# A change to a kernel

A Trainium2 kernel in Tile. Each change is traced through the code before it is run; then its result is given, and at the end why.

## The inputs

From the reference program:

~~~python
kernel_name = 'mk_flamingo_gated_d2_seqx_r4_c6ae40'
~~~

The reference program's inputs, by name, type and shape:

~~~text
x: float32 [16, 128, 512]
ctx_512: float32 [16, 128, 128]
g_xattn: float32 [2]
g_ffn: float32 [2]
L0_xattn_Wq: float32 [2048, 512]
L0_xattn_w_kc_q: float32 [16, 128, 384]
L0_xattn_w_kc_kv: float32 [16, 128, 128]
L0_xattn_W_qr: float32 [16, 384, 64]
L0_xattn_W_kr: float32 [16, 128, 64]
L0_xattn_Wo: float32 [512, 2048]
L0_ffn_Wr: float32 [512, 8]
L0_ffn_br: float32 [8]
L0_ffn_W1: float32 [512, 2048]
L0_ffn_b1: float32 [2048]
L0_ffn_W2: float32 [2048, 512]
L0_ffn_b2: float32 [512]
L0_ffn_A1: float32 [8, 16, 512]
L0_ffn_B1: float32 [8, 2048, 16]
L0_ffn_A2: float32 [8, 16, 2048]
L0_ffn_B2: float32 [8, 512, 16]
L1_xattn_Wq: float32 [512, 512]
L1_xattn_Wkv_expand: float32 [1024, 128]
L1_xattn_Wout: float32 [512, 512]
L1_ffn_U: float32 [8, 512, 64]
L1_ffn_V: float32 [8, 64, 512]
L1_ffn_W1: float32 [512, 512]
L1_ffn_b1: float32 [512]
L1_ffn_W2: float32 [512, 8]
L1_ffn_b2: float32 [8]
~~~

## The kernel

This version passes the check below. Parts that the changes do not touch are left out, as marked.

~~~python
from contextlib import ExitStack
import concourse.bass as bass
import concourse.tile as tile
from concourse import mybir
from concourse.bass import ts
from concourse.masks import make_causal_mask, make_identity
from concourse._compat import with_exitstack
F32 = mybir.dt.float32
AF = mybir.ActivationFunctionType
ALU = mybir.AluOpType
AX = mybir.AxisListType
PSUM = bass.MemoryType.PSUM
P = 128
NB = 16
D = 512
ND = D // P
GB = 4
NG = NB // GB
GT = GB * P
H = 16
NPAIR = H // 2
R = 64
QC = 3
FF = 2048
NF = FF // P
E = 8
ER = 16
LORA_SCALE = 2.0
HD = 32
K2 = 8
BK = 32
NK = P // BK
AHEAD = 2
R2 = 64
EPS = 1e-5
MASKED = -3.4028234663852886e38
# ... lines 37 to 46 left out
):
    nc = tc.nc
    const = ctx.enter_context(tc.tile_pool(name="const", bufs=1))
    xp = ctx.enter_context(tc.tile_pool(name="xp", bufs=1))
    wp = ctx.enter_context(tc.tile_pool(name="wp", bufs=1))
    lnp = ctx.enter_context(tc.tile_pool(name="lnp", bufs=2))
    ps_mm = ctx.enter_context(tc.tile_pool(name="ps_mm", bufs=4, space=PSUM))
    ps_tr = ctx.enter_context(tc.tile_pool(name="ps_tr", bufs=2, space=PSUM))
    ps_acc = ctx.enter_context(tc.tile_pool(name="ps_acc", bufs=2, space=PSUM))
    def mm_tile(name):
        return ps_mm.tile([P, 512], F32, tag="mm", name=name)
    def tr_tile(name):
        return ps_tr.tile([P, 512], F32, tag="tr", name=name)
    def acc_tile(name):
        return ps_acc.tile([P, 512], F32, tag="acc", name=name)
    flip = [0]
    def evacuate(dst, src):
        flip[0] ^= 1
        if flip[0]:
            nc.vector.tensor_copy(dst, src)
        else:
            nc.scalar.copy(dst, src)
    ident = const.tile([P, P], F32, name="ident")
    make_identity(nc, ident)
    mv1 = const.tile([P, NB, 2], F32, name="mv1")
    rstd1 = const.tile([P, NB], F32, name="rstd1")
    eps_t = const.tile([P, 1], F32, name="eps_t")
    nc.gpsimd.memset(eps_t, EPS)
    order = const.tile([P, E], F32, name="order")
    for e in range(E):
        nc.gpsimd.memset(order[:, e : e + 1], float(E - e))
    xt = []
    for b in range(NB):
        t = xp.tile([P, D], F32, tag=f"x{b}", name=f"x{b}")
        xt.append(t)
    gates = const.tile([P, 4], F32, name="gates")
    gate_x = [gates[:, i : i + 1] for i in range(2)]
    gate_f = [gates[:, 2 + i : 3 + i] for i in range(2)]
    cos_sb = const.tile([P, P], F32, name="cos_sb")
    sin_sb = const.tile([P, P], F32, name="sin_sb")
    wkr_sb = wp.tile([P, H * R], F32, tag="w4", name="wkr_sb")
    fq = wp.tile([P, ND, H * R], F32, tag="w16", name="fq")
    fo = wp.tile([P, H, D], F32, tag="w32a", name="fo")
    wr_sb = const.tile([P, ND, E], F32, name="wr_sb")
    br_sb = const.tile([P, E], F32, name="br_sb")
    bias1_sb = const.tile([P, NF], F32, name="bias1_sb")
    bias2_sb = const.tile([P, D], F32, name="bias2_sb")
    mw2_sb = const.tile([P, ND, K2], F32, name="mw2_sb")
    mb1_sb = const.tile([P, ND], F32, name="mb1_sb")
    mb2_sb = const.tile([P, K2], F32, name="mb2_sb")
    def layernorm_T(layer, g):
        n = f"{layer}_{g}"
        xnT = lnp.tile([P, ND, GT], F32, tag="xnT", name=f"xnT_{n}", bufs=1)
        mv = lnp.tile([P, GB, 2], F32, tag="mv", name=f"mv_{n}")
        for i in range(GB):
            st = lnp.tile([P, 6], F32, tag="st", name=f"st_{n}_{i}")
            nc.vector.bn_stats(st, xt[g * GB + i])
            nc.vector.bn_aggr(mv[:, i, :], st)
        rstd = lnp.tile([P, GB], F32, tag="rstd", name=f"rstd_{n}")
        nc.scalar.activation(rstd, mv[:, :, 1], AF.Sqrt, bias=eps_t)
        nc.vector.reciprocal(rstd, rstd)
        for i in range(GB):
            xn = lnp.tile([P, D], F32, tag="xn", name=f"xn_{n}_{i}")
            nc.vector.tensor_scalar(
                xn, xt[g * GB + i], mv[:, i, 0:1], rstd[:, i : i + 1],
                ALU.subtract, ALU.mult,
            )
            tr = tr_tile(f"xtr_{n}_{i}")
            for c in range(ND):
                nc.tensor.transpose(tr[:, ts(c, P)], xn[:, ts(c, P)], ident)
            evacuate(xnT[:, :, ts(i, P)], tr.rearrange("p (c t) -> p c t", t=P))
        return xnT
    ordered = [False]
    def matmul(*args, **kw):
        ins = nc.tensor.matmul(*args, **kw)
        if ordered[0]:
            tc.keep_in_program_order(ins)
    def transpose(*args):
        ins = nc.tensor.transpose(*args)
        if ordered[0]:
            tc.keep_in_program_order(ins)
    def send(dst, src):
        ins = nc.sync.dma_start(out=dst, in_=src)
        if ordered[0]:
            tc.keep_in_program_order(ins)
    def residual(b, ps, gate):
        nc.vector.scalar_tensor_tensor(xt[b], ps, gate, xt[b], ALU.mult, ALU.add)
    def exp_normalised(small, src, dst, n):
        nmx = small.tile([P, 4], F32, tag="nmx", name=f"nmx_{n}")
# ... lines 136 to 138 left out
        den = small.tile([P, 4], F32, tag="den", name=f"den_{n}")
        for i in range(4):
            nc.scalar.activation(
                dst[:, ts(i, P)], src[:, ts(i, P)], AF.Exp,
                bias=nmx[:, i : i + 1], accum_out=den[:, i : i + 1],
            )
        rden = small.tile([P, 4], F32, tag="rden", name=f"rden_{n}")
        nc.vector.reciprocal(rden, den)
        d3 = dst.rearrange("p (i l) -> p i l", l=P)
        nc.gpsimd.tensor_tensor(
            d3, d3, rden.unsqueeze(2).to_broadcast([P, 4, P]), ALU.mult
        )
    with tc.tile_pool(name="a0", bufs=2) as ap, tc.tile_pool(name="a0s", bufs=3) as sp:
        def load_kv(g):
            kv = ap.tile([P, GB, P], F32, tag="kv", name=f"kv_{g}", bufs=1)
            send(kv, kvc[g * GB : (g + 1) * GB].rearrange("b l d -> l b d"))
            return kv
        def rope(g, kv):
            kvr = ap.tile([P, GB, P], F32, tag="kvr", name=f"kvr_{g}")
            rot = ap.tile([P, GB, P], F32, tag="e", name=f"rot_{g}", bufs=3)
            half = P // 2
            cos_b = cos_sb.unsqueeze(1).to_broadcast([P, GB, P])
            nc.gpsimd.tensor_tensor(kvr, kv, cos_b, ALU.mult)
            for lo, hi in ((0, half), (half, 0)):
                nc.gpsimd.tensor_tensor(
                    rot[:, :, lo : lo + half], kv[:, :, hi : hi + half],
                    sin_sb[:, lo : lo + half].unsqueeze(1).to_broadcast([P, GB, half]),
                    ALU.mult,
                )
            nc.gpsimd.tensor_tensor(
                kvr[:, :, :half], kvr[:, :, :half], rot[:, :, :half], ALU.subtract
            )
            nc.gpsimd.tensor_tensor(
                kvr[:, :, half:], kvr[:, :, half:], rot[:, :, half:], ALU.add
            )
            return kvr
        def key(g, p, kvT):
            k_ps = tr_tile(f"k_ps{g}_{p}")
            matmul(k_ps, wkr_sb[:, ts(p, P)], kvT, start=True, stop=True)
            k_p = ap.tile([P, GT], F32, tag=f"k{p}", name=f"k_{g}_{p}", bufs=1)
            evacuate(k_p, k_ps)
            return k_p
        def query(g, p, xnT):
            q_ps = tr_tile(f"q_ps{g}_{p}")
            for c in range(ND):
                matmul(
                    q_ps, fq[:, c, ts(p, P)], xnT[:, c, :],
                    start=(c == 0), stop=(c == ND - 1),
                )
            q_p = ap.tile([P, GT], F32, tag=f"q{p}", name=f"q_{g}_{p}", bufs=1)
            evacuate(q_p, q_ps)
            return q_p
        kvr_0 = kvT_0 = xnT_0 = None
        k_0, q_0 = [], []
        right_pools = ExitStack()
        op = right_pools.enter_context(tc.tile_pool(name="foldo", bufs=4, side="right"))
        with tc.tile_pool(name="fold", bufs=3, side="right") as fp:
            loaded = []
            def load_pair(p):
                wq_p = fp.tile([P, 2, D], F32, tag="wq", name=f"wq_{p}")
                wcq_p = fp.tile([P, 2, QC, P], F32, tag="wcq", name=f"wcq_{p}")
                wqr_p = fp.tile([P, 2, QC, R], F32, tag="wqr", name=f"wqr_{p}")
                hs = slice(2 * p, 2 * p + 2)
                nc.sync.dma_start(
                    out=wcq_p, in_=wcqT[hs].rearrange("h (p c) k -> p h c k", c=QC)
                )
                nc.sync.dma_start(
                    out=wqr_p, in_=wqr[hs].rearrange("h (p c) r -> p h c r", c=QC)
                )
                nc.sync.dma_start(
                    out=wq_p,
                    in_=wq[2 * p * P : (2 * p + 2) * P, :].rearrange("(h p) d -> p h d", p=P),
                )
                loaded.append((wq_p, wcq_p, wqr_p))
            load_pair(0)
            kv_0 = load_kv(0)
            nc.scalar.dma_start(out=cos_sb, in_=cos_t)
            nc.scalar.dma_start(out=sin_sb, in_=sin_t)
            for b in range(GB):
                nc.scalar.dma_start(out=xt[b], in_=x[b])
            nc.scalar.dma_start(out=wkr_sb, in_=wkr)
            nc.scalar.dma_start(out=gates[:, 0:2], in_=g_x.partition_broadcast(P))
            nc.scalar.dma_start(out=gates[:, 2:4], in_=g_f.partition_broadcast(P))
            nc.scalar.activation(gates, gates, AF.Tanh)
            def fold_first(p):
                _, wcq_p, wqr_p = loaded[p]
                m_sb = fp.tile([P, 2, R], F32, tag="m", name=f"m_{p}")
                for j in range(2):
                    m_ps = mm_tile(f"m_ps{p}_{j}")
                    for c in range(QC):
                        nc.tensor.matmul(
                            m_ps[:, : 2 * R], wcq_p[:, j, c, :], wqr_p[:, :, c, :],
                            start=(c == 0), stop=(c == QC - 1),
                        )
                    nc.vector.tensor_copy(m_sb[:, j, :], m_ps[:, ts(j, R)])
                return m_sb
            def fold_second(p, m_sb):
                wq_p = loaded[p][0]
                for j in range(2):
                    f_ps = mm_tile(f"f_ps{p}_{j}")
                    for c in range(ND):
                        nc.tensor.matmul(
                            f_ps[:, ts(c, P)], wq_p[:, j, ts(c, P)], m_sb,
                            start=True, stop=True,
                        )
                    nc.scalar.copy(
                        fq[:, :, ts(2 * p + j, R)],
                        f_ps.rearrange("p (c r) -> p c r", r=P)[:, :, ts(j, R)],
                    )
            for p in range(1, 3):
                load_pair(p)
            m_next = fold_first(0)
            kvr_0 = rope(0, kv_0)
            tr = tr_tile("kvtr_0")
            for i in range(GB):
                nc.tensor.transpose(tr[:, ts(i, P)], kvr_0[:, i, :], ident)
            kvT_0 = ap.tile([P, GT], F32, tag="kvT", name="kvT_0", bufs=1)
            evacuate(kvT_0, tr)
            for p in range(NPAIR):
                m_now = m_next
                if p + 3 < NPAIR:
                    load_pair(p + 3)
                if p + 1 < NPAIR:
                    m_next = fold_first(p + 1)
                fold_second(p, m_now)
                k_0.append(key(0, p, kvT_0))
                if p == 0:
                    xnT_0 = layernorm_T("a0", 0)
                q_0.append(query(0, p, xnT_0))
        for b in range(GB, NB):
            nc.scalar.dma_start(out=xt[b], in_=x[b])
        rp = right_pools.enter_context(tc.tile_pool(name="a0r", bufs=2, side="right"))
        def load_outward(p):
            wckv_p = op.tile([P, 2, P], F32, tag="wckv", name=f"wckv_{p}")
            send(wckv_p, wckv[2 * p : 2 * p + 2].rearrange("h k d -> k h d"))
            wo_p = op.tile([P, 2, D], F32, tag="wo", name=f"wo_{p}")
            send(
                wo_p,
                woT[2 * p * P : (2 * p + 2) * P, :].rearrange("(h p) d -> p h d", p=P),
            )
            return wckv_p, wo_p
        def fold_outward(p, wckv_p, wo_p):
            for j in range(2):
                o_ps = tr_tile(f"o_ps{p}_{j}")
                matmul(o_ps, wckv_p[:, j, :], wo_p[:, j, :], start=True, stop=True)
                evacuate(fo[:, 2 * p + j, :], o_ps)
        outward = [load_outward(p) for p in range(4)]
        for t, src in (
            (wr_sb, f_wr.rearrange("(c p) e -> p c e", p=P)),
            (br_sb, f_br.partition_broadcast(P)),
            (bias1_sb, f_b1.rearrange("(c p) -> p c", p=P)),
            (bias2_sb, f_b2.partition_broadcast(P)),
            (mw2_sb, m_w2.rearrange("(c p) e -> p c e", p=P)),
            (mb1_sb, m_b1.rearrange("(c p) -> p c", p=P)),
            (mb2_sb, m_b2.partition_broadcast(P)),
        ):
            nc.sync.dma_start(out=t, in_=src)
        def deviations(g):
            mv = lnp.tile([P, GB, 2], F32, tag="mv", name=f"mv_a0_{g}")
            for i in range(GB):
                st = lnp.tile([P, 6], F32, tag="st", name=f"st_a0_{g}_{i}")
                tc.keep_in_program_order(nc.vector.bn_stats(st, xt[g * GB + i]))
                nc.vector.bn_aggr(mv[:, i, :], st)
            rstd = lnp.tile([P, GB], F32, tag="rstd", name=f"rstd_a0_{g}")
            nc.scalar.activation(rstd, mv[:, :, 1], AF.Sqrt, bias=eps_t)
            nc.vector.reciprocal(rstd, rstd)
            xnT = lnp.tile([P, ND, GT], F32, tag="xnT", name=f"xnT_a0_{g}", bufs=1)
            normal[g] = xnT, mv, rstd
        def normalise(g, i):
            xnT, mv, rstd = normal[g]
            xn = xns[g, i] = lnp.tile([P, D], F32, tag="xn", name=f"xn_a0_{g}_{i}")
            nc.vector.tensor_scalar(
                xn, xt[g * GB + i], mv[:, i, 0:1], rstd[:, i : i + 1],
                ALU.subtract, ALU.mult,
            )
        def turn(g, i):
            xnT = normal[g][0]
            xn = xns.pop((g, i))
            tr = acc_tile(f"xtr_a0_{g}_{i}")
            for c in range(ND):
                transpose(tr[:, ts(c, P)], xn[:, ts(c, P)], ident)
            evacuate(xnT[:, :, ts(i, P)], tr.rearrange("p (c t) -> p c t", t=P))
        xns = {}
        def latents(g):
            tr = acc_tile(f"kvtr_{g}")
            for i in range(GB):
                transpose(tr[:, ts(i, P)], roped[g][:, i, :], ident)
            kvT = ap.tile([P, GT], F32, tag="kvT", name=f"kvT_{g}", bufs=1)
            evacuate(kvT, tr)
            roped[g] = roped[g], kvT
        roped, normal = {0: (kvr_0, kvT_0)}, {}
        k_r, q_r = {0: k_0}, {0: q_0}
        ebs, eTs, cxs = {}, {}, {}
        def score(b):
            g, i = divmod(b, GB)
            scores = [mm_tile(f"s_ps{b}_{t}") for t in range(4)]
            for p in range(NPAIR):
                for j in range(2):
                    rows = slice(j * R, (j + 1) * R)
                    matmul(
                        scores[p // 4 * 2 + j][:, ts(p % 4, P)],
                        q_r[g][p][rows, ts(i, P)], k_r[g][p][rows, ts(i, P)],
                        start=True, stop=True,
                    )
            eb = rp.tile([P, H, P], F32, tag="eb", name=f"eb_{b}")
            eTs[b] = rp.tile([P, H, P], F32, tag="eT", name=f"eT_{b}")
            for t in range(4):
                e = ap.tile([P, 4 * P], F32, tag="e", name=f"e_{b}_{t}", bufs=3)
                exp_normalised(sp, scores[t], e, f"a0_{b}_{t}")
                nc.vector.transpose(
                    eb[:, 4 * t : 4 * t + 4, :], e.rearrange("p (n l) -> p n l", l=P)
                )
            ebs[b] = eb
        def carry(b):
            for q in range(NK):
                for k in range(NK):
                    send(eTs[b][ts(k, BK), :, ts(q, BK)], ebs[b][ts(q, BK), :, ts(k, BK)])
        def gather(b):
            g, i = divmod(b, GB)
            cxs[b] = []
            for t in range(4):
                c_ps = tr_tile(f"c_ps{b}_{t}")
                matmul(
                    c_ps, roped[g][0][:, i, :],
                    eTs[b][:, 4 * t : 4 * t + 4, :].rearrange("p n q -> p (n q)"),
                    start=True, stop=True,
                )
                c_sb = ap.tile([P, 4 * P], F32, tag=f"c{t}", name=f"c_{b}_{t}", bufs=1)
                evacuate(c_sb, c_ps)
                cxs[b].append(c_sb)
        def project(b):
            y_ps = acc_tile(f"y_ps{b}")
            for t in range(4):
                for n in range(4):
                    h = 8 * (t // 2) + 2 * n + t % 2
                    matmul(
                        y_ps, cxs[b][t][:, ts(n, P)], fo[:, h, :],
                        start=(t == 0 and n == 0), stop=(t == 3 and n == 3),
                    )
            residual(b, y_ps, gate_x[0])
        def keys_and_queries(g, pairs):
            for p in pairs:
                k_r[g].append(key(g, p, roped[g][1]))
                q_r[g].append(query(g, p, normal[g][0]))
        def load_quarters(u):
            q = op.tile([P, 4, 2, P], F32, tag="wo", name=f"quarters_{u}")
            if u < NF // 2:
                near, far = ts(u, P), ts(u + NF // 2, P)
                for n, (half, cols) in enumerate(((0, near), (1, near), (1, far), (0, far))):
                    rows = slice(half * 2 * P, (half + 1) * 2 * P)
                    send(q[:, n], f_w1[rows, cols].rearrange("(c p) f -> p c f", p=P))
            else:
                for n in range(2):
                    rows = slice((u - NF // 2 + n * NF // 2) * P, (u - NF // 2 + n * NF // 2 + 1) * P)
                    send(
                        q[:, 2 * n : 2 * n + 2],
                        f_w2[rows].rearrange("p (h c f) -> p h c f", h=2, c=2),
                    )
            sums = op.tile([P, 4, 2, P], F32, tag="wo", name=f"sums_{u}")
            return q, sums
        def sum_quarters(u, q, sums):
            a, b, c, d = [q[:, n] for n in range(4)]
            if u < NF // 2:
                parts = ((d, c, ALU.add), (sums[:, 0], a, ALU.subtract),
                         (a, d, ALU.subtract), (b, sums[:, 1], ALU.subtract))
            else:
                parts = ((b, a, ALU.subtract), (d, sums[:, 0], ALU.subtract),
                         (d, b, ALU.subtract), (c, sums[:, 1], ALU.subtract))
            for n, (x0, x1, what) in enumerate(parts):
                nc.gpsimd.tensor_tensor(sums[:, n], x0, x1, what)
        def keep_quarters(u, q, sums):
            if u < NF // 2:
                send(w1_kept[u][:, :3], q[:, :3])
                send(w1_kept[u][:, 3:], sums)
            else:
                c = u - NF // 2
                flat = sums.rearrange("p n c f -> p n (c f)")
                for n in range(4):
                    send(w2_kept[n][:, c, :], flat[:, n])
        wd = ctx.enter_context(tc.tile_pool(name="wd", bufs=1, space=bass.MemoryType.DRAM))
        w1_kept = [wd.tile([P, 7, 2, P], F32, name=f"w1_{u}") for u in range(NF // 2)]
        w2_kept = [wd.tile([P, NF // 2, D // 2], F32, name=f"w2_{n}") for n in range(4)]
        quarters = []
        def combine_next():
            t = len(quarters)
            quarters.append(load_quarters(t) if t < NF else None)
            if 1 <= t <= NF:
                sum_quarters(t - 1, *quarters[t - 1])
            if 2 <= t <= NF + 1:
                keep_quarters(t - 2, *quarters[t - 2])
        def load_up(g, m):
            w = ups[g, m] = ring1[:, m % 2, : 7 * 2 * P].rearrange(
                "p (n c f) -> p n c f", n=7, c=2
            )
            send(w, w1_kept[m])
        ups = {}
        ordered[0] = True
        score(0)
        for p in range(NPAIR):
            fold_outward(p, *outward[p])
            if p + 4 < NPAIR:
                outward.append(load_outward(p + 4))
            if p == 3:
                kv_next = load_kv(1)
                score(1)
                carry(0)
                roped[1] = rope(1, kv_next)
                deviations(1)
                for i in range(2):
                    normalise(1, i)
        latents(1)
        for i in range(GB):
            turn(1, i)
            if i + 2 < GB:
                normalise(1, i + 2)
        for s in range(NB + AHEAD):
            b = s - AHEAD
            g = s // GB + 1
            if b >= 0:
                gather(b)
            if g < NG and g > 1 and s % GB == 2:
                latents(g)
            if g < NG and g > 1 and s % GB >= 2:
                for i in range(2):
                    turn(g, s % GB * 2 - 4 + i)
            if AHEAD <= s < NB:
                score(s)
            if s == NB + AHEAD - 1:
                right_pools.close()
                wf_pool = tc.tile_pool(name="wf", bufs=1, side="right")
                wf = wf_pool.__enter__()
                a1_sb = wf.tile([P, ND, E * ER], F32, name="a1_sb")
                b1_sb = wf.tile([P, FF], F32, name="b1_sb")
                a2_sb = wf.tile([P, NF, E * ER], F32, name="a2_sb")
                b2_sb = wf.tile([P, D], F32, name="b2_sb")
                send(a1_sb, f_a1T.rearrange("(c p) r -> p c r", p=P))
                ring1 = wp.tile([P, 2, FF], F32, tag="w16", name="ring1")
                for m in range(2):
                    load_up(0, m)
                send(b1_sb, f_b1T)
                send(a2_sb, f_a2T.rearrange("(c p) r -> p c r", p=P))
                send(b2_sb, f_b2T)
            if b >= 0:
                project(b)
            if 0 < s < NB:
                carry(s)
            for _ in range(0 if s < AHEAD else 2 if s % GB < 2 else 1):
                combine_next()
            if g < NG and (g > 1 or s % GB == 3):
                if s % GB in (1, 2):
                    if s % GB == 1:
                        roped[g] = rope(g, kv_next)
                        deviations(g)
                    for i in range(2):
                        normalise(g, s % GB * 2 - 2 + i)
                elif s % GB == 0:
                    kv_next = load_kv(g)
                elif s % GB == 3:
                    k_r[g], q_r[g] = [], []
                    keys_and_queries(g, range(NPAIR))
    half = GT // 2
    lo, hi = slice(0, half), slice(half, GT)
    pool0 = ExitStack()
    fp = pool0.enter_context(tc.tile_pool(name="f0", bufs=1))
    tp = pool0.enter_context(tc.tile_pool(name="f0t", bufs=8))
    sp = pool0.enter_context(tc.tile_pool(name="f0s", bufs=1))
    ring2 = wp.tile([P, 4, NF // 2, D // 2], F32, tag="w32a", name="ring2")
    s3 = ring2[:, 3]
    b2_d = fp.tile([P, D // 2], F32, name="b2_d")
    nc.vector.tensor_tensor(b2_d, b2_sb[:, : D // 2], b2_sb[:, D // 2 :], ALU.subtract)
    downs = []
    def load_down():
        n = len(downs)
        if n == 7 * NG:
            return
        w = ring2[:, n % 3]
        downs.append(w)
        near, far = f_w2[: FF // 2], f_w2[FF // 2 :]
        src = (
# ... lines 518 to 523 left out
    for _ in range(3):
# ... lines 525 to 527 left out
    def measure(g):
        q = Group()
        q.g = g
        q.mv = lnp.tile([P, GB, 2], F32, tag="mv", name=f"mv_f0_{g}")
        for i in range(GB):
            st = lnp.tile([P, 6], F32, tag="st", name=f"st_f0_{g}_{i}")
            nc.vector.bn_stats(st, xt[g * GB + i])
            nc.vector.bn_aggr(q.mv[:, i, :], st)
        q.rstd = lnp.tile([P, GB], F32, tag="rstd", name=f"rstd_f0_{g}")
        nc.scalar.activation(q.rstd, q.mv[:, :, 1], AF.Sqrt, bias=eps_t)
        nc.vector.reciprocal(q.rstd, q.rstd)
        return q
    def standardise(q, part):
        g = q.g
        if part == 0:
            q.xnT = lnp.tile([P, ND, GT], F32, tag="xnT", name=f"xnT_f0_{g}", bufs=1)
        for i in range(2 * part, 2 * part + 2):
            xn = lnp.tile([P, D], F32, tag="xn", name=f"xn_f0_{g}_{i}")
            nc.vector.tensor_scalar(
                xn, xt[g * GB + i], q.mv[:, i, 0:1], q.rstd[:, i : i + 1],
                ALU.subtract, ALU.mult,
            )
            tr = tr_tile(f"xtr_f0_{g}_{i}")
            for c in range(ND):
                transpose(tr[:, ts(c, P)], xn[:, ts(c, P)], ident)
            evacuate(q.xnT[:, :, ts(i, P)], tr.rearrange("p (c t) -> p c t", t=P))
    def moments1(b):
        st = lnp.tile([P, 6], F32, tag="st", name=f"st_a1_{b}")
        nc.vector.bn_stats(st, xt[b])
        nc.vector.bn_aggr(mv1[:, b, :], st)
    def deviations1(bs):
        nc.scalar.activation(rstd1[:, bs], mv1[:, bs, 1], AF.Sqrt, bias=eps_t)
        nc.vector.reciprocal(rstd1[:, bs], rstd1[:, bs])
    def tokens1(b, dst):
        xn = lnp.tile([P, D], F32, tag="xn", name=f"xn_a1_{b}")
        nc.vector.tensor_scalar(
            xn, xt[b], mv1[:, b, 0:1], rstd1[:, b : b + 1], ALU.subtract, ALU.mult
        )
        tr = tr_tile(f"xtr_a1_{b}")
        for c in range(ND):
            transpose(tr[:, ts(c, P)], xn[:, ts(c, P)], ident)
        evacuate(dst[:, :, ts(b % GB, P)], tr.rearrange("p (c t) -> p c t", t=P))
    def route(q):
        g, xnT = q.g, q.xnT
        r_ps = mm_tile(f"r_ps{g}")
        for i in range(GB):
            for c in range(ND):
                matmul(
                    r_ps[:, ts(i, E)], xnT[:, c, ts(i, P)], wr_sb[:, c, :],
                    start=(c == 0), stop=(c == ND - 1),
                )
        def small(name, w=E):
            shape = [P, GB, w] if w > 1 else [P, GB]
            return sp.tile(shape, F32, tag=name, name=f"{name}_{g}")
        def per_token(v):
            return v.unsqueeze(2).to_broadcast([P, GB, E])
# ... lines 584 to 589 left out
        nc.vector.tensor_reduce(top, pr, AX.X, ALU.max)
        nc.vector.tensor_tensor(pr, pr, per_token(top), ALU.subtract)
        nc.scalar.activation(pr, pr, AF.Exp)
        tot = small("tot", 1)
        nc.vector.tensor_reduce(tot, pr, AX.X, ALU.add)
        nc.vector.reciprocal(tot, tot)
        nc.vector.tensor_tensor(pr, pr, per_token(tot), ALU.mult)
        w_k, sel_k = [], []
        for k in range(2):
# ... lines 599 to 602 left out
            nc.vector.tensor_tensor(
                sel, sel, order.unsqueeze(1).to_broadcast([P, GB, E]), ALU.mult
            )
            first = small(f"first{k}", 1)
            nc.vector.tensor_reduce(first, sel, AX.X, ALU.max)
            nc.vector.tensor_tensor(sel, sel, per_token(first), ALU.is_equal)
            if k == 0:
                nc.vector.scalar_tensor_tensor(pr, sel, -4.0, pr, ALU.mult, ALU.add)
            w_k.append(w)
            sel_k.append(sel)
        q.ratio, q.first, q.both = small("ratio", 1), small("gw0", 1), small("gws", 1)
        nc.vector.reciprocal(q.ratio, w_k[0])
        nc.vector.tensor_tensor(q.ratio, q.ratio, w_k[1], ALU.mult)
        nc.vector.tensor_tensor(q.both, w_k[0], w_k[1], ALU.add)
        nc.vector.tensor_scalar(q.both, q.both, gate_f[0], None, ALU.mult)
        nc.vector.tensor_scalar(q.first, w_k[0], gate_f[0], None, ALU.mult)
        q.sel = sel_k
    def spread(q):
        g = q.g
        q.selT = []
        for what in range(3):
            wide = tp.tile([P, GB * E, ER], F32, tag="t", name=f"wide_{g}_{what}")
            if what < 2:
# ... lines 626 to 628 left out
                )
            else:
                nc.gpsimd.tensor_copy(
                    wide.rearrange("p (i e) r -> p i (e r)", e=E),
# ... lines 633 to 636 left out
            for i in range(GB):
                transpose(tr[:, ts(i, P)], wide[:, i, :], ident)
            t = fp.tile([P, GT], F32, tag=f"selT{what}", name=f"selT_{g}_{what}")
            evacuate(t, tr)
            q.selT.append(t)
        q.ratioT = q.selT[2]
        t_ps = tr_tile(f"t_ps{g}")
        for c in range(ND):
            matmul(
                t_ps, a1_sb[:, c, :], q.xnT[:, c, :], start=(c == 0), stop=(c == ND - 1)
            )
        q.t1 = []
        for k in range(2):
            t = fp.tile([P, GT], F32, tag=f"t1_{k}", name=f"t1_{g}_{k}")
            nc.vector.scalar_tensor_tensor(
                t, t_ps, LORA_SCALE, q.selT[k], ALU.mult, ALU.mult
            )
            q.t1.append(t)
    def quarter_tokens(q):
        g, xnT = q.g, q.xnT
        b11, b12 = xnT[:, :2, lo], xnT[:, :2, hi]
        b21, b22 = xnT[:, 2:, lo], xnT[:, 2:, hi]
        t_1, t_2, t_3, t_4 = [
            fp.tile([P, 2, half], F32, tag=f"T{n}", name=f"T{n}_{g}") for n in range(4)
        ]
        nc.vector.tensor_tensor(t_1, b12, b11, ALU.subtract)
        nc.vector.tensor_tensor(t_2, b22, t_1, ALU.subtract)
        nc.gpsimd.tensor_tensor(t_3, b22, b12, ALU.subtract)
        nc.vector.tensor_tensor(t_4, b21, t_2, ALU.subtract)
        q.rhs = [b11, b21, t_4, t_1, t_2, t_3, b22]
    def up_pair(q, m):
        g = q.g
        w = ups.pop((g, m))
        far = m + NF // 2
        bias, bias_f = bias1_sb[:, m : m + 1], bias1_sb[:, far : far + 1]
        ps = [tr_tile(f"hs_ps{g}_{m}_{n}") for n in range(2)]
        ps += [mm_tile(f"ht_ps{g}_{m}_{n}") for n in range(2)]
        def product(bank, cols, n):
            dst = ps[bank][:, cols]
            for c in range(2):
                matmul(dst, w[:, n, c, :], q.rhs[n][:, c, :], start=c == 0, stop=c == 1)
            return dst
        def part(name):
            return fp.tile([P, half], F32, tag=name, name=f"{name}_{g}_{m}", bufs=2)
        def biased_sum(dst, product, bias, other):
            nc.vector.scalar_tensor_tensor(dst, product, bias, other, ALU.add, ALU.add)
        base = tp.tile([P, GT], F32, tag="t", name=f"base_{g}_{m}")
        base_f = tp.tile([P, GT], F32, tag="t", name=f"base_{g}_{far}")
        p1, u2, u3, u4 = part("p1"), part("u2"), part("u3"), part("u4")
        nc.scalar.copy(p1, product(0, lo, 0))
        biased_sum(base[:, lo], product(1, lo, 1), bias, p1)
        nc.vector.tensor_tensor(u2, product(2, lo, 4), p1, ALU.add)
        nc.vector.tensor_tensor(u3, product(0, hi, 5), u2, ALU.add)
        p5 = product(1, hi, 3)
        nc.vector.tensor_tensor(u4, p5, u2, ALU.add)
        biased_sum(base_f[:, hi], p5, bias_f, u3)
        biased_sum(base[:, hi], product(2, hi, 6), bias, u4)
        biased_sum(base_f[:, lo], product(3, lo, 2), bias_f, u3)
        if m + 2 < NF // 2:
            load_up(g, m + 2)
        elif g + 1 < NG:
            load_up(g + 1, m + 2 - NF // 2)
        return base, base_f
    def adapt_pair(q, m, bases):
        g = q.g
        if m == 0:
            q.near = fp.tile([P, NF // 2, 2, half], F32, tag="near", name=f"near_{g}")
            q.far = fp.tile([P, NF // 2, 2, half], F32, tag="far", name=f"far_{g}")
            q.s2 = fp.tile([P, NF // 2, half], F32, tag="s2", name=f"s2_{g}")
        acts = []
        for j, base in enumerate(bases):
            f = m + j * NF // 2
            second = tp.tile([P, GT], F32, tag="t", name=f"a_{g}_{f}")
            for k, a in ((1, second), (0, base)):
# ... lines 711 to 713 left out
                nc.scalar.activation(a, a, AF.Gelu_apprx_tanh)
            nc.vector.tensor_tensor(second, second, q.ratioT, ALU.mult)
            mix = (q.near, q.far)[j][:, m].rearrange("p h t -> p (h t)")
            nc.gpsimd.tensor_tensor(mix, base, second, ALU.add)
            acts.append((f, (base, second)))
        a11, a21, a22 = q.near[:, m, 0], q.near[:, m, 1], q.far[:, m, 1]
        nc.gpsimd.tensor_tensor(s3[:, m], a11, a21, ALU.subtract)
        nc.gpsimd.tensor_tensor(a21, a21, a22, ALU.add)
        nc.gpsimd.tensor_tensor(q.s2[:, m], a21, a11, ALU.subtract)
        return acts
    def adapt(q, m, acts):
        if m == 0:
            q.t2_ps = [acc_tile(f"t2_ps{q.g}_{k}") for k in range(2)]
        for f, act in acts:
            for k in range(2):
                matmul(
                    q.t2_ps[k], a2_sb[:, f, :], act[k],
                    start=(f == 0), stop=(f == NF - 1),
                )
    def second_ranks(q):
        g = q.g
        t2 = []
        for k in range(2):
            t = tp.tile([P, GT], F32, tag="t", name=f"t2_{g}_{k}")
            nc.vector.scalar_tensor_tensor(
                t, q.t2_ps[k], LORA_SCALE, q.selT[k], ALU.mult, ALU.mult
            )
            t2.append(t)
        nc.vector.tensor_tensor(t2[0], t2[0], t2[1], ALU.add)
        q.t2 = t2[0]
    def down(q, n):
# ... lines 745 to 751 left out
        for i in range(2):
            dst = y_ps[:, ts(i, half)]
            for c in range(NF // 2):
                matmul(
                    dst, a[:, c, ts(i, P)], w[:, c, :],
                    start=(c == 0), stop=(c == NF // 2 - 1 and extra is None),
                )
            if extra is not None:
                t = 2 * extra[0] + i
                matmul(dst, q.t2[:, ts(t, P)], extra[1], start=False, stop=True)
        if n == 2:
            a12 = q.far[:, :, 0]
            nc.gpsimd.tensor_tensor(a12, a12, q.s2, ALU.subtract)
        targets = (
            ((0, lo), (0, hi), (1, lo), (1, hi)), ((0, hi), (1, lo), (1, hi)), ((0, lo),),
            ((1, lo), (1, hi)), ((0, hi), (1, hi)), ((0, hi),), ((1, lo),),
        )[n]
        for i in range(2):
            for h, cols in targets:
                t = 2 * h + i
                dst = xt[g * GB + t][:, cols]
                nc.vector.scalar_tensor_tensor(
                    dst, y_ps[:, ts(i, half)], q.first[:, t : t + 1], dst,
                    ALU.mult, ALU.add,
                )
        load_down()
    def bias_out(q):
        for i in range(GB):
            b = q.g * GB + i
            nc.vector.scalar_tensor_tensor(
                xt[b], bias2_sb, q.both[:, i : i + 1], xt[b], ALU.mult, ALU.add
            )
    q = measure(0)
# ... lines 785 to 788 left out
    for g in range(NG):
        held = None
        for m in range(NF // 2):
            bases = up_pair(q, m)
            if g == 0 and m == 0:
                spread(q)
            if held is not None:
                adapt(q, m - 1, held)
            held = adapt_pair(q, m, bases)
            if g > 0 and m == 3:
                for b in range((g - 1) * GB, g * GB):
                    moments1(b)
        last = g == NG - 1
        if last:
            deviations1(slice(0, g * GB))
        else:
            nxt = measure(g + 1)
        down(q, 0)
# ... lines 807 to 809 left out
        for n in range(1, 7):
            down(q, n)
            if last:
                if n == 1:
                    xa_0 = lnp.tile([P, ND, GT], F32, tag="xnT", name="xnT_a1_0", bufs=1)
# ... lines 815 to 829 left out
    aqo_sb = wp.tile([P, 2 * ND, D], F32, tag="w16", name="aqo_sb")
    nc.sync.dma_start(out=aqo_sb[:, :ND, :], in_=a_wqT.rearrange("(c p) d -> p c d", p=P))
    nc.sync.dma_start(out=aqo_sb[:, ND:, :], in_=a_woT.rearrange("(c p) d -> p c d", p=P))
    akv_sb = wp.tile([P, 2 * D], F32, tag="w4", name="akv_sb")
    nc.sync.dma_start(out=akv_sb, in_=a_wkvT)
    wf_pool.__exit__(None, None, None)
    wm = ctx.enter_context(tc.tile_pool(name="wm", bufs=1, side="right"))
    mw_sb = wm.tile([P, 3 * ND, D], F32, name="mw_sb")
    for i, w in enumerate((m_w1, m_vT, m_uT)):
        nc.sync.dma_start(
            out=mw_sb[:, i * ND : (i + 1) * ND, :], in_=w.rearrange("(c p) d -> p c d", p=P)
        )
    scratch = wp.tile([P, 2 + AHEAD, H, P], F32, tag="w32a", name="scratch")
    nc.gpsimd.memset(scratch[:, :AHEAD], 0.0)
    with tc.tile_pool(name="l1", bufs=2) as ap, tc.tile_pool(name="l1s", bufs=3) as sp:
        scale = 1.0 / float(HD) ** 0.5
        causal = sp.tile([P, P], F32, name="causal", bufs=1)
# ... lines 847 to 849 left out
        def drain(dst, src):
            if near[0]:
                nc.vector.tensor_copy(dst, src)
            else:
                evacuate(dst, src)
        mvf = sp.tile([P, NB, 2], F32, tag="mvf", name="mvf", bufs=1)
        rstdf = sp.tile([P, NB], F32, tag="rstdf", name="rstdf", bufs=1)
        def normal(b):
            xn = lnp.tile([P, D], F32, tag="xn", name=f"xn_f1_{b}")
            nc.vector.tensor_scalar(
                xn, xt[b], mvf[:, b, 0:1], rstdf[:, b : b + 1], ALU.subtract, ALU.mult
            )
            return xn
        def turned(layer, b, xn, dst):
            tr = tr_tile(f"xtr_{layer}_{b}")
            for c in range(ND):
                transpose(tr[:, ts(c, P)], xn[:, ts(c, P)], ident)
            drain(dst[:, :, ts(b % GB, P)], tr.rearrange("p (c t) -> p c t", t=P))
        kv, kvT, xa, ks, qs = {}, {}, {}, {}, {}
        def load_latents(g):
            kv[g] = ap.tile([P, GB, P], F32, tag="kv", name=f"kv1_{g}", bufs=1)
            send(kv[g], kvc[g * GB : (g + 1) * GB].rearrange("b l d -> l b d"))
        def latents(g):
            tr = tr_tile(f"kv1tr_{g}")
            for i in range(GB):
                transpose(tr[:, ts(i, P)], kv[g][:, i, :], ident)
            kvT[g] = ap.tile([P, GT], F32, tag="kvT", name=f"kv1T_{g}")
            drain(kvT[g], tr)
            if g + 1 < NG:
                load_latents(g + 1)
        def keys(g, c):
            k_ps = tr_tile(f"k1_ps{g}_{c}")
            matmul(k_ps, akv_sb[:, ts(c, P)], kvT[g], start=True, stop=True)
            k_c = ap.tile([P, GT], F32, tag=f"k{c}", name=f"k1_{g}_{c}", bufs=1)
            drain(k_c, k_ps)
            ks.setdefault(g, []).append(k_c)
        def tokens(g, i):
            if i == 0:
                xa[g] = lnp.tile([P, ND, GT], F32, tag="xnT", name=f"xnT_a1_{g}", bufs=1)
            tokens1(g * GB + i, xa[g])
        def queries(g, c):
            q_ps = tr_tile(f"q1_ps{g}_{c}")
            for d in range(ND):
                matmul(
                    q_ps, aqo_sb[:, d, ts(c, P)], xa[g][:, d, :],
                    start=(d == 0), stop=(d == ND - 1),
                )
            q_c = ap.tile([P, GT], F32, tag=f"q{c}", name=f"q1_{g}_{c}")
            drain(q_c, q_ps)
            qs.setdefault(g, []).append(q_c)
        vs, eTs, ebs, oTs = {}, {}, {}, {}
        def score(b):
            g, i = divmod(b, GB)
            v_ps = tr_tile(f"v1_ps{b}")
            matmul(
                v_ps, kvT[g][:, ts(i, P)], akv_sb[:, D:], start=True, stop=True
            )
            vs[b] = ap.tile([P, D], F32, tag="v", name=f"v1_{b}", bufs=AHEAD + 1)
            nc.scalar.copy(vs[b], v_ps)
            scores = [mm_tile(f"s1_ps{b}_{j}") for j in range(4)]
            for jp in range(2):
                for c in range(ND):
                    for j in (2 * jp, 2 * jp + 1):
                        rows = slice(j * HD, (j + 1) * HD)
                        matmul(
                            scores[j][:, ts(c, P)],
                            qs[g][c][rows, ts(i, P)], ks[g][c][rows, ts(i, P)],
                            start=True, stop=True,
                        )
            eTs[b] = scratch[:, b % AHEAD]
            ebs[b] = scratch[:, AHEAD + b % 2]
            for j in range(4):
                e = ap.tile([P, 4 * P], F32, tag="e", name=f"e1_{b}_{j}", bufs=4)
                nc.vector.scalar_tensor_tensor(
                    e.rearrange("p (c l) -> p c l", l=P),
                    scores[j].rearrange("p (c l) -> p c l", l=P),
                    scale, causal_b, ALU.mult, ALU.add,
                )
                exp_normalised(sp, e, e, f"a1_{b}_{j}")
                nc.vector.transpose(
                    ebs[b][:, 4 * j : 4 * j + 4, :], e.rearrange("p (c l) -> p c l", l=P)
                )
        def carry(b):
            for q in range(NK):
                for k in range(q + 1):
                    send(eTs[b][ts(k, BK), :, ts(q, BK)], ebs[b][ts(q, BK), :, ts(k, BK)])
        def values(b):
            o_ps = acc_tile(f"o1_ps{b}")
            for c in range(ND):
                for j in range(4):
                    h = 4 * c + j
                    matmul(
                        o_ps[j * HD : (j + 1) * HD, ts(c, P)],
                        vs[b][:, ts(h, HD)], eTs[b][:, 4 * j + c, :],
                        start=True, stop=True,
                    )
            oTs[b] = ap.tile([P, 4 * P], F32, tag="oT", name=f"o1T_{b}")
            nc.scalar.copy(oTs[b], o_ps)
        def project(b):
            y_ps = acc_tile(f"y1_ps{b}")
            for c in range(ND):
                matmul(
                    y_ps, oTs[b][:, ts(c, P)], aqo_sb[:, ND + c, :],
                    start=(c == 0), stop=(c == ND - 1),
                )
            residual(b, y_ps, gate_x[1])
            st = lnp.tile([P, 6], F32, tag="st", name=f"st_f1_{b}")
            nc.vector.bn_stats(st, xt[b])
            nc.vector.bn_aggr(mvf[:, b, :], st)
        xf, hs, al, av, avT = {}, {}, {}, {}, {}
        def ffn_tokens(g):
            xf[g] = ap.tile([P, ND, GT], F32, tag="xf", name=f"xnT_f1_{g}")
            bs = slice(g * GB, (g + 1) * GB)
            nc.scalar.activation(rstdf[:, bs], mvf[:, bs, 1], AF.Sqrt, bias=eps_t)
            nc.vector.reciprocal(rstdf[:, bs], rstdf[:, bs])
            for b in range(g * GB, (g + 1) * GB):
                turned("f1", b, normal(b), xf[g])
        def hidden(g, c):
# ... lines 968 to 973 left out
            h_c = ap.tile([P, GT], F32, tag=f"h{c}", name=f"h1_{g}_{c}", bufs=1)
# ... lines 975 to 981 left out
        def shares(g):
# ... lines 983 to 989 left out
            a = al[g] = sp.tile([P, GB, K2], F32, tag="al", name=f"al_{g}")
# ... lines 991 to 994 left out
            red = sp.tile([P, GB], F32, tag="red", name=f"red_{g}")
# ... lines 996 to 1002 left out
        def ranks(b):
# ... lines 1004 to 1010 left out
            av[b] = ap.tile([P, D], F32, tag="av", name=f"av_{b}")
# ... lines 1012 to 1016 left out
        def turn_ranks(b):
            tr = tr_tile(f"avtr_{b}")
            for c in range(ND):
                transpose(tr[:, ts(c, P)], av[b][:, ts(c, P)], ident)
            avT[b] = ap.tile([P, D], F32, tag="avT", name=f"avT_{b}")
            drain(avT[b], tr)
        def mixture(b):
            y_ps = acc_tile(f"my_ps{b}")
            for c in range(ND):
                matmul(
                    y_ps, avT[b][:, ts(c, P)], mw_sb[:, 2 * ND + c, :],
                    start=(c == 0), stop=(c == ND - 1),
                )
            residual(b, y_ps, gate_f[1])
            done.append(b)
        done = []
        def store(keep):
            while len(done) > keep:
                b = done.pop(0)
                send(out[b], xt[b])
        def next_queries(g):
            for i in range(GB):
                yield 3, lambda i=i: tokens(g, i)
            for c in range(ND):
                yield 16, lambda c=c: queries(g, c)
        def mixtures(g):
            for c in range(ND):
                yield 16, lambda c=c: hidden(g, c)
            yield 5, lambda: shares(g)
            b = g * GB
            for n in range(GB + 2):
                if n < GB:
                    yield 16, lambda n=n: ranks(b + n)
                if 1 <= n <= GB:
                    yield 3, lambda n=n: turn_ranks(b + n - 1)
                if 2 <= n:
                    yield 16, lambda n=n: mixture(b + n - 2)
        def at(step, units):
            return [(step, n, u) for n, u in units]
# ... lines 1056 to 1059 left out
        def take(step, cost):
            owed[0] += cost
            while owed[0] > 0:
                if not fill or fill[0][0] > step:
                    owed[0] = 0
                    break
                _, n, unit = fill.pop(0)
                unit()
                owed[0] -= n
# ... lines 1069 to 1110 left out
        for _, unit in mixtures(NG - 1):
# ... lines 1112 to 1114 left out
def _rope_tables():
    import numpy as np
    inv = np.float32(1.0) / np.power(
        np.float32(10000.0), np.arange(0, P, 2, dtype=np.float32) / np.float32(P)
    )
    freqs = np.arange(P, dtype=np.float32)[:, None] * inv.astype(np.float32)[None, :]
    sin = np.repeat(np.sin(freqs), 2, axis=-1).astype(np.float32)
    cos = np.repeat(np.cos(freqs), 2, axis=-1).astype(np.float32)
    return sin, cos
def kernel(**inputs):
# ... lines 1125 to 1164 left out
    for name, v in arrays.items():
        v = np.ascontiguousarray(v)
        sent[f"in_{name}"] = v
        aps.append(
            nc.dram_tensor(
# ... lines 1170 to 1172 left out
    aps.append(nc.dram_tensor("out_0", (NB, P, D), F32, kind="ExternalOutput").ap())
# ... lines 1174 to 1178 left out
~~~

## The check

Each version is built for the chip and then run in the instruction-level simulator with its race detector on. The run must end, and the outputs must be finite and agree with the reference within bounds. A version can fail by a data race, a semaphore race, a deadlock, NaN or inf, wrong values, a read of memory that it has not written, or a refusal by the build. The simulator fills memory that was never written with NaN and refuses most reads of bytes that still belong to an earlier tile. Tile gives a tile its slot at its first write; tiles of one tag take their slots in the order in which the code first writes them, while other ready work may be reordered; a deadlock over slots is found when the kernel is built. The race detector takes semaphore waits and drains, with what follows from them, as order. Queue order serves between TensorE's matmuls and transposes, except in the row-tile case below; on another engine it does not order a compute instruction's write after an earlier compute instruction's read, whatever the distance. It also counts as data races, when nothing orders them, two engines on one PSUM bank and 32-partition quadrant, reads included; two matmuls from different row tiles of one tiling mode into one bank and quadrant; and two Pool instructions in which different Q7 cores both read or both write the same 16 partitions, the cores being counted from each operand's start partition. A wait on an engine's compute instruction covers its earlier compute instructions. Most reads of SBUF or PSUM bytes last written under another tensor's name are refused, padding included.

## Change 1, to the kernel above

~~~diff
--- before.py
+++ after.py
@@ -188,6 +188,33 @@
             q_p = ap.tile([P, GT], F32, tag=f"q{p}", name=f"q_{g}_{p}", bufs=1)
             evacuate(q_p, q_ps)
             return q_p
+        normal, xns, turned = {}, {}, {}
+        def deviations(g):
+            mv = lnp.tile([P, GB, 2], F32, tag="mv", name=f"mv_a0_{g}")
+            for i in range(GB):
+                st = lnp.tile([P, 6], F32, tag="st", name=f"st_a0_{g}_{i}")
+                tc.keep_in_program_order(nc.vector.bn_stats(st, xt[g * GB + i]))
+                nc.vector.bn_aggr(mv[:, i, :], st)
+            rstd = lnp.tile([P, GB], F32, tag="rstd", name=f"rstd_a0_{g}")
+            nc.scalar.activation(rstd, mv[:, :, 1], AF.Sqrt, bias=eps_t)
+            nc.vector.reciprocal(rstd, rstd)
+            normal[g] = mv, rstd
+        def normalise(g, i):
+            mv, rstd = normal[g]
+            xn = xns[g, i] = lnp.tile([P, D], F32, tag="xn", name=f"xn_a0_{g}_{i}")
+            nc.vector.tensor_scalar(
+                xn, xt[g * GB + i], mv[:, i, 0:1], rstd[:, i : i + 1],
+                ALU.subtract, ALU.mult,
+            )
+        def turn(g, i):
+            xn = xns.pop((g, i))
+            if i == 0:
+                turned[g] = lnp.tile([P, ND, GT], F32, tag="xnT", name=f"xnT_a0_{g}", bufs=1)
+            xnT = turned[g]
+            tr = acc_tile(f"xtr_a0_{g}_{i}")
+            for c in range(ND):
+                transpose(tr[:, ts(c, P)], xn[:, ts(c, P)], ident)
+            evacuate(xnT[:, :, ts(i, P)], tr.rearrange("p (c t) -> p c t", t=P))
         kvr_0 = kvT_0 = xnT_0 = None
         k_0, q_0 = [], []
         right_pools = ExitStack()
@@ -265,6 +292,10 @@
                 if p == 0:
                     xnT_0 = layernorm_T("a0", 0)
                 q_0.append(query(0, p, xnT_0))
+                if p == NPAIR - 2:
+                    deviations(1)
+                    for i in range(2):
+                        normalise(1, i)
         for b in range(GB, NB):
             nc.scalar.dma_start(out=xt[b], in_=x[b])
         rp = right_pools.enter_context(tc.tile_pool(name="a0r", bufs=2, side="right"))
@@ -293,32 +324,6 @@
             (mb2_sb, m_b2.partition_broadcast(P)),
         ):
             nc.sync.dma_start(out=t, in_=src)
-        def deviations(g):
-            mv = lnp.tile([P, GB, 2], F32, tag="mv", name=f"mv_a0_{g}")
-            for i in range(GB):
-                st = lnp.tile([P, 6], F32, tag="st", name=f"st_a0_{g}_{i}")
-                tc.keep_in_program_order(nc.vector.bn_stats(st, xt[g * GB + i]))
-                nc.vector.bn_aggr(mv[:, i, :], st)
-            rstd = lnp.tile([P, GB], F32, tag="rstd", name=f"rstd_a0_{g}")
-            nc.scalar.activation(rstd, mv[:, :, 1], AF.Sqrt, bias=eps_t)
-            nc.vector.reciprocal(rstd, rstd)
-            xnT = lnp.tile([P, ND, GT], F32, tag="xnT", name=f"xnT_a0_{g}", bufs=1)
-            normal[g] = xnT, mv, rstd
-        def normalise(g, i):
-            xnT, mv, rstd = normal[g]
-            xn = xns[g, i] = lnp.tile([P, D], F32, tag="xn", name=f"xn_a0_{g}_{i}")
-            nc.vector.tensor_scalar(
-                xn, xt[g * GB + i], mv[:, i, 0:1], rstd[:, i : i + 1],
-                ALU.subtract, ALU.mult,
-            )
-        def turn(g, i):
-            xnT = normal[g][0]
-            xn = xns.pop((g, i))
-            tr = acc_tile(f"xtr_a0_{g}_{i}")
-            for c in range(ND):
-                transpose(tr[:, ts(c, P)], xn[:, ts(c, P)], ident)
-            evacuate(xnT[:, :, ts(i, P)], tr.rearrange("p (c t) -> p c t", t=P))
-        xns = {}
         def latents(g):
             tr = acc_tile(f"kvtr_{g}")
             for i in range(GB):
@@ -326,7 +331,7 @@
             kvT = ap.tile([P, GT], F32, tag="kvT", name=f"kvT_{g}", bufs=1)
             evacuate(kvT, tr)
             roped[g] = roped[g], kvT
-        roped, normal = {0: (kvr_0, kvT_0)}, {}
+        roped = {0: (kvr_0, kvT_0)}
         k_r, q_r = {0: k_0}, {0: q_0}
         ebs, eTs, cxs = {}, {}, {}
         def score(b):
@@ -379,7 +384,7 @@
         def keys_and_queries(g, pairs):
             for p in pairs:
                 k_r[g].append(key(g, p, roped[g][1]))
-                q_r[g].append(query(g, p, normal[g][0]))
+                q_r[g].append(query(g, p, turned[g]))
         def load_quarters(u):
             q = op.tile([P, 4, 2, P], F32, tag="wo", name=f"quarters_{u}")
             if u < NF // 2:
@@ -443,9 +448,6 @@
                 score(1)
                 carry(0)
                 roped[1] = rope(1, kv_next)
-                deviations(1)
-                for i in range(2):
-                    normalise(1, i)
         latents(1)
         for i in range(GB):
             turn(1, i)
~~~

### Trace

1. The hunks, in order.
 - Hunk 1 (near `query`): defines `normal, xns, turned`, `deviations`, `normalise` and `turn` earlier. `normal[g]` is now `mv, rstd`. The `xnT` tile (tag "xnT", bufs=1, pool `lnp`) is now made in `turn` at `i == 0` and kept in `turned[g]`. PSUM is still reached through `acc_tile`.
 - Hunk 2 (fold loop): at `p == NPAIR - 2`, that is p = 6, `deviations(1)` and `normalise(1, 0)`, `normalise(1, 1)` are issued. They touch tags "mv", "st", "rstd" and "xn", and they read `xt[4]` to `xt[7]`.
 - Hunk 3: removes the old definitions after the loop.
 - Hunk 4: `roped` alone is set there; `normal` is no longer reset.
 - Hunk 5: `query` takes `turned[g]` instead of `normal[g][0]`.
 - Hunk 6: removes `deviations(1)` and the two `normalise` calls from the `p == 3` branch of the outward loop.

2. Names in hunk 1. `turn` uses `acc_tile`, `transpose`, `evacuate` and `ident`, all defined above it. `deviations` uses `lnp`, `xt` and `eps_t`, also above. Later in the function `def normal(b)` and `def turned(layer, b, xn, dst)` rebind two of the names, since a `with` block opens no new scope. Are the a0 closures called after that? The last calls of `turn`, `normalise` and `keys_and_queries` are in the loop `for s in range(NB + AHEAD)`, before the l1 block. The rebinding therefore harms nothing.

3. The `xnT` tile. Could its slot change hands early? With bufs=1 the holder is `xnT_a0_0`, read by `query(0, p, xnT_0)` for p = 0 to 7. The first write of `xnT_a0_1` is the `evacuate` in `turn(1, 0)`, which the code places after the outward loop, hence after the read at p = 7. For g = 2 the first write comes at s = 6 in `turn(2, 0)`, after `keys_and_queries(1, ...)` at s = 3. For g = 3 it comes at s = 10, after s = 7. The last group ends at s = 11, and the f0 tile is written later. The order of first writes matches the code.

4. Hunk 5's read. At s = 3, g = 1: `turned[1]` holds four blocks, written by `turn(1, 0)` to `turn(1, 3)` before the s loop, covering `ts(0, P)` to `ts(3, P)` of GT = 512. At s = 7, g = 2: `turn` ran at s = 6 for i = 0, 1 and at s = 7 for i = 2, 3, ahead of `keys_and_queries` in the same trip. At s = 11, g = 3 does the same. All columns are written under the name that is read.

5. Tags "mv", "rstd" and "xn" at the new place. The `lnp` pool has bufs=2. `layernorm_T("a0", 0)` at p = 0 used one "mv" and one "rstd", so group 1 takes the second of each. "xn" has had `xn_a0_0_0` to `xn_a0_0_3`; their transposes were issued at p = 0, so slots come free for `xn_a0_1_0` and `xn_a0_1_1`. These two stay held until `turn(1, 0)` and `turn(1, 1)`. Between p = 6 and those turns, is another "xn" first written? `normalise(1, 2)` comes after `turn(1, 0)`, and no other printed line in between makes one. No cycle over slots arises here.

6. Operands. The moved VectorE and ScalarE instructions read and write SBUF in F32 with the forms they had. `eps_t` was set by `nc.gpsimd.memset(eps_t, EPS)` at the start. No new space is taken, since the tags and shapes are the same.

7. Who writes `xt[4]` to `xt[7]` before p = 6? The moved reads are `nc.vector.bn_stats(st, xt[g * GB + i])` with g = 1, i = 0 to 3, so `xt[4]`, `xt[5]`, `xt[6]`, `xt[7]`, and the `tensor_scalar` in `normalise(1, i)`, which reads `xt[4]` and `xt[5]`. Now the writers:
 - `t = xp.tile([P, D], F32, tag=f"x{b}", name=f"x{b}")` only makes the tiles and writes nothing.
 - Ahead of the fold loop, `for b in range(GB): nc.scalar.dma_start(out=xt[b], in_=x[b])` fills b = 0 to 3 only.
 - The rest come from `for b in range(GB, NB): nc.scalar.dma_start(out=xt[b], in_=x[b])`, which stands after the fold loop, at the indent of the `with` that closes `fold`.
 So at p = 6 the code has issued no write of `xt[4]` to `xt[7]`.

8. Could the loads still come first by Tile's ordering? Tile derives dependencies from the order in which the code traces the accesses. A read traced before any write has no write to wait for, and the later DMA becomes a write after that read: it has to wait for `bn_stats` instead of the other way round. Other ready work may be reordered, but the load of `xt[4]` conflicts with the earlier-traced read, so it cannot pass it. In the earlier version the reads stood in the `p == 3` branch of the outward loop, past that load loop, and had a write to wait for. The move drops that wait.

9. Could another tensor's data be in those bytes? The tags `x4` to `x7` are used once each, in pool `xp`, so there is no earlier holder by tag. The bytes have never been written, and the simulator fills such memory with NaN. `bn_stats` on `xt[4]` therefore reads unwritten memory first, before any NaN could run through `mv`, `rstd`, `xn`, the keys' queries and the outputs of blocks 4 to 7. Since Tile gives a slot only at the first write, the build might object to a read of a tile that has none; what the builder does there is not shown by the printed lines, and the Trainium skill does not say.

10. The remaining neighbours. At p = 6 `ordered[0]` is still False, but `deviations` calls `tc.keep_in_program_order` on `bn_stats` regardless, as it did before. ScalarE's Sqrt there follows `AF.Sqrt` of `layernorm_T` and adds no hazard by itself. The outward loop loses only VectorE and ScalarE work, and `latents(1)` depends on `rope(1, kv_next)`, which stays.

11. Weighing. The slot order, the renamed holders and `turned[g]` all close. The early `deviations(1)` does not: it reads `xt[4]` to `xt[7]` before the loop that loads them, on every schedule. The forecast is a failure by a read of never-written memory, met at the first `bn_stats` of group 1; a refusal by the build for the same read, or NaN as its visible form, is the lesser possibility.

Verdict before the run: it reads memory that it has not written, or goes out of bounds (chance of passing: 3 in 100).

### Result

The version read memory that it had not written, or went out of bounds.

~~~text
RuntimeError: Attempt to read data for sbuf tensor x4_98 (id: 15) accessed memory that's uninitialized
~~~

## Trying a fix

Steps 7 and 8 found this fault: `x4_98` is `xt[4]`, the first block that `deviations(1)` reads at `p == NPAIR - 2`. A repair has to issue the loads of blocks 4 to 15 ahead of that read. Issued at `p == 0`, they also precede `normalise(1, i)`.

~~~diff
--- before.py
+++ after.py
@@ -292,4 +292,6 @@
                 if p == 0:
                     xnT_0 = layernorm_T("a0", 0)
+                    for b in range(GB, NB):
+                        nc.scalar.dma_start(out=xt[b], in_=x[b])
                 q_0.append(query(0, p, xnT_0))
                 if p == NPAIR - 2:
@@ -297,6 +299,4 @@
                     for i in range(2):
                         normalise(1, i)
-        for b in range(GB, NB):
-            nc.scalar.dma_start(out=xt[b], in_=x[b])
         rp = right_pools.enter_context(tc.tile_pool(name="a0r", bufs=2, side="right"))
         def load_outward(p):
~~~

The twelve loads are traced at p = 0, so `bn_stats` and `tensor_scalar` at p = 6 have a write to wait for. Each tile is still loaded once, into its own tag, so no space is added. The remaining risk is a second fault that the first hid: the kept `bn_stats` now heads the ordered instructions, and two "xn" slots stay held until `turn(1, 0)` and `turn(1, 1)`. Neither closes a cycle in the printed lines. Chance of passing: 88 in 100.

The patched version passed the check.

The patched version passed, so the reads of blocks 4 to 7 at p = 6 now have loads to wait for; it was not run on a chip. The patch cures the fault and keeps the whole early placement. It gives up the later issue of twelve loads, of which only blocks 4 to 7 are needed at p = 6. The try says that a repair has to issue the loads of blocks 4 to 15 early, which asks too much: the loads of blocks 8 to 15 could have stayed after the fold loop. The two hunks were tested only together.

## Why change 1 failed

Tile derives dependencies from the order in which the code traces the accesses: a read waits only for writes traced before it, and a load traced later has to follow the read. Before the change the calls stood in the `p == 3` branch of the outward loop, after the loads, and so waited for them.

A chip would be harmed (not run): by the code, the statistics of blocks 4 to 7 and the normalised blocks 4 and 5 would be made from whatever SBUF held.

The trace in hindsight. The forecast was right. The deciding steps, 7 and 8, hold: step 7 set the reads beside the two load loops, and step 8 closed the escape through reordering.

The result settles the doubt in step 9: the build let the read through, and the simulator stopped on it before NaN showed in any output. The pass of the patched version bears out that the slots, the names and `turned[g]`, which steps 2 to 5 cleared, hid no second fault that the check finds.

To carry over. When a block of reads is moved earlier in a Tile kernel, find the writes that fill each tile it reads (here the DMA loads), index by index, and check that the code still issues them before the new place; a write traced later has to follow the read.
